# A change to a kernel

A Trainium2 kernel in raw Bass. Each change is traced through the code before it is run; then its result is given, and at the end why.

## The kernel

This version passes the check below. Parts that the changes do not touch are left out, as marked.

~~~python
from contextlib import ExitStack
import concourse.bass as bass
from concourse import mybir
F32 = mybir.dt.float32
BF16 = mybir.dt.bfloat16
F32R = mybir.dt.float32r
I32 = mybir.dt.int32
ALU = mybir.AluOpType
ACT = mybir.ActivationFunctionType
AX = mybir.AxisListType
P = 128
EPS = 1e-5
MASKED = -1e30
def vit_layer(nc, patches_T, tok_wT, tok_b, bq, bk, bv_row, gate_wT, gate_b,
              w1, b1, w3, b3, w2, b2, sw1, sw3, sb13_T, sw2, sb2, out):
    K_IN, TOK = patches_T.shape
    D = tok_wT.shape[1]
    IMG = 36
    KC = K_IN // P
    C = D // P
# ... lines 21 to 33 stand in the diff
    HALVES = [(0, KC // 2), (KC // 2, KC)]
    NT = TOK // P
    TOP = 2
    DT = 3
    R = (TOP * TOK - E) // P + E
# ... lines 39 to 44 left out
    h1_dram = nc.dram_tensor("h1_rows", (TOK, D), F32).ap()
    y_dram = nc.dram_tensor("y_rows", (TOP * TOK + R * P, D), F32).ap()
    with ExitStack() as ctx:
        def sb(name, shape, dt=F32):
            return ctx.enter_context(nc.sbuf_tensor(name, shape, dt))
        def sem(name):
            return ctx.enter_context(nc.semaphore(name))
        with ExitStack() as early:
            def split(name, width):
                return early.enter_context(nc.sbuf_tensor(name, [P, KC, width], F32R))
            w_hi, w_lo = split("w_hi", D), split("w_lo", D)
            patch_hi = [split(f"patch_hi{i}", CH) for i in range(2)]
# ... lines 57 to 63 stand in the diff
        rank = sb("rank", [P, NT, E])
        hot = sb("hot", [P, TOP, NT, E])
# ... lines 66 to 68 left out
        work = sb("work", [P, 6 * HID])
        hidT = sb("hidT", [P, 2, NHC, P])
# ... lines 71 to 79 stand in the diff
        part = sb("part", [P, 1], I32)
        part_f = sb("part_f", [P, 1])
        head_i = sb("head_i", [P, 1], I32)
        head_f = sb("head_f", [P, 1])
        own_head = sb("own_head", [P, HPC])
# ... lines 85 to 89 left out
        eps = sb("eps", [P, 1])
        neg_one = sb("neg_one", [P, 1])
# ... lines 92 to 110 stand in the diff
        xg = gath[:, 0:2 * D].rearrange("p (u d) -> p u d", u=2)
        hsT = gath[:, TOP * NT * D:TOP * NT * D + 2 * NHC * GT].rearrange("p (u m t) -> p u m t", u=2, m=NHC)
        yg = gath[:, 0:TOP * NT * D].rearrange("p (t k d) -> p t k d", t=NT, k=TOP)
        QN = C * HPC * TT
        AN = NH * TT
        VN = NH * 32
        BN = max(2 * (QN + AN + VN), E * H2 + NE * D)
# ... lines 118 to 126 stand in the diff
        mv = sb("mv", [P, 2, 2])
        var_eps = sb("var_eps", [P, 2, 1])
# ... lines 129 to 179 left out
        ps_lo = ctx.enter_context(nc.psum_tensor("ps_lo", [P, 4, 512], F32))
        ps_hi = ctx.enter_context(nc.psum_tensor("ps_hi", [P, 4, 512], F32))
        slice_loaded = [sem(f"slice_loaded{i}") for i in range(len(SLICES))]
        small_loaded = sem("small_loaded")
        patch_loaded = [sem(f"patch_loaded{n}") for n in range(len(CHUNKS))]
# ... lines 185 to 194 left out
        lo_ready = sem("lo_ready")
        pool_lo_ready = sem("pool_lo_ready")
# ... lines 197 to 204 stand in the diff
        av_done = sem("av_done")
        zT_ready = sem("zT_ready")
# ... lines 207 to 212 left out
        h1_stored = sem("h1_stored")
# ... lines 214 to 263 left out
            return t if t < SF else t + R
        LOOP0 = 4
# ... lines 266 to 271 stand in the diff
        def y_bank(t):
            return ps_hi[:, 0 if t % 2 == 1 and t != SF - 1 else 3, 0:D]
        def routed_y_bank(r):
            return ps_hi[:, 0 if isinstance(r, int) and r == R - 1 else 3, 0:D]
        def sum_of(t):
            if t < DT:
                return acc[:, t, :]
            banks = [ps_hi[:, 2]] + [ps_lo[:, i] for i in (2, 3, 0, 1)] + [ps_hi[:, 1]]
            return banks[t - DT][:, 0:D]
        def small_inputs():
            return [(bias_d[:, :], tok_b), (qk[:, 0, :], bq), (qk[:, 1, :], bk),
                    (vrow[:, :], bv_row.partition_broadcast(P)),
# ... lines 284 to 287 left out
        def _(sp):
            s, m = CHUNKS[0]
            for i, (a, b) in enumerate(SLICES):
                sp.dma_start(wT[:, a:b, :],
                             tok_wT[a * P:b * P, :].rearrange("(k p) d -> p k d", p=P)).then_inc(slice_loaded[i], 16)
                sp.dma_start(patch[:, a:b, s:s + m], patches_T[a * P:b * P, s:s + m].rearrange(
                    "(k p) t -> p k t", p=P)).then_inc(slice_loaded[i], 16)
            for n, (s, m) in list(enumerate(CHUNKS))[1:]:
                sp.dma_start(patch[:, :, s:s + m],
                             patches_T[:, s:s + m].rearrange("(k p) t -> p k t", p=P)).then_inc(patch_loaded[n], 16)
                if n == 1:
                    for dst, src in small_inputs():
                        sp.dma_start(dst, src).then_inc(small_loaded, 16)
            full_rows = (HID // P) * P
            sp.dma_start(sb13[:, :, :], sb13_T).then_inc(sbias_loaded, 16)
            for e, (a, c, d) in [(SH, (sw1, sw3, sw2))] + [(e, (w1[e], w3[e], w2[e])) for e in range(E)]:
                for i, w in enumerate((a, c)):
                    sp.dma_start(w13[:, :, e * H2 + i * HID:e * H2 + (i + 1) * HID],
                                 w.rearrange("(c p) n -> p c n", p=P)).then_inc(weights_loaded, 16)
                sp.dma_start(w2s[:, 0:HID // P, e * D:(e + 1) * D],
                             d[0:full_rows, :].rearrange("(c p) n -> p c n", p=P)).then_inc(weights_loaded, 16)
                sp.dma_start(w2s[0:HID - full_rows, NHC - 1, e * D:(e + 1) * D],
                             d[full_rows:HID, :]).then_inc(weights_loaded, 16)
            with sp.Fori(0, NA - 1) as t:
# ... lines 312 to 318 stand in the diff
            sp.wait_ge(h1tr_done, NA)
            sp.dma_start(resid[:, 0:NT, :], h1_dram.rearrange("(t p) d -> p t d", p=P)).then_inc(resid_loaded, 16)
            for i, b in enumerate((b1, b3)):
                sp.dma_start(b13[:, 0:E * H2].rearrange("p (e x) -> p e x", e=E)[:, :, i * HID:(i + 1) * HID],
                             b.partition_broadcast(P)).then_inc(rbias_loaded, 16)
            sp.dma_start(b2b[:, 0:E * D].rearrange("p (e x) -> p e x", e=E),
                         b2.partition_broadcast(P)).then_inc(rbias_loaded, 16)
            sp.wait_ge(y_stored[0], 16 * ((R + 1) // 2))
            sp.wait_ge(y_stored[1], 16 * (R // 2))
            for t in range(NT):
                sp.dma_start(yg[:, t, :, :], y_dram[TOP * t * P:TOP * (t + 1) * P, :].rearrange(
                    "(p k) d -> p k d", k=TOP)).then_inc(yg_loaded[t], 16)
            for i, (a, b) in enumerate(BATCHES):
                sp.wait_ge(final_ready[i], b - a)
                sp.dma_start(out[a * P:b * P, :].rearrange("(t p) d -> p t d", p=P),
                             acc[:, a:b, :]).then_inc(out_stored, 16)
            sp.wait_ge(out_stored, 16 * len(BATCHES))
        @block.gpsimd
        def _(pool):
            chain = [0]
            def link(ins):
                chain[0] += 1
                ins.then_inc(pool_chain, 1)
                pool.wait_ge(pool_chain, chain[0])
            nc.gpsimd.memset(half_neg[:, :], -0.5)
            nc.gpsimd.memset(eps[:, :], EPS)
# ... lines 345 to 351 stand in the diff
            nc.gpsimd.affine_select(out=before[:, :], in_=ones_f[:, :], compare_op=ALU.is_gt, fill=0.0, base=0,
                                    pattern=[[1, P]], channel_multiplier=-1)
# ... lines 354 to 365 stand in the diff
            nc.gpsimd.tensor_copy(iota_b[:, :], iota_row[:, :])
            link(nc.gpsimd.tensor_copy(part_f[:, :], part[:, :]))
            nc.gpsimd.memset(sel[:, NT, :], 0.0).then_inc(consts_ready, 1)
            def inverse_deviation(t, u, rows):
                pool.wait_ge(mv_ready, t + 1)
                nc.gpsimd.tensor_tensor(var_eps[0:rows, u, :], mv[0:rows, u, 1:2], eps[0:rows, :],
                                        ALU.add).then_inc(vareps_ready, 1)
                pool.wait_ge(vareps_ready, t + 1)
                nc.gpsimd.tensor_tensor(rstd[0:rows, u, :], var_eps[0:rows, u, :], half_neg[0:rows, :],
                                        ALU.pow).then_inc(rstd_ready, 1)
# ... lines 376 to 383 stand in the diff
                pool.wait_ge(hi_ready, split_count(n, 1))
# ... lines 385 to 394 stand in the diff
                r = resid[:, g * GRP:(g + 1) * GRP, :]
                nc.gpsimd.tensor_tensor(r, r, b2b[:, SH * D:(SH + 1) * D].unsqueeze(1).broadcast_to([P, GRP, D]),
                                        ALU.add).then_inc(resid_ready, 1)
            def gather(r):
# ... lines 399 to 401 left out
                nc.gpsimd.indirect_dma_start(
                    out=xg[:, r % 2, :], out_offset=None, in_=h1_dram,
                    in_offset=bass.IndirectOffsetOnAxis(ap=idx[:, r:r + 1], axis=0),
                ).then_inc(xg_loaded[r % 2], 16)
            def scatter(r):
                pool.wait_ge(y_ready, SF + r + 1)
                nc.gpsimd.indirect_dma_start(
                    out=y_dram, out_offset=bass.IndirectOffsetOnAxis(ap=dest[:, r:r + 1], axis=0),
# ... lines 410 to 413 left out
            nc.gpsimd.tensor_tensor(ids[:, :, 0:R], in_tile,
                                    part_f[:, :].unsqueeze(1).broadcast_to([P, TOP * NT, R]), ALU.mult)
            for k in range(TOP):
                nc.gpsimd.tensor_tensor(ids[:, k * NT:(k + 1) * NT, R:2 * R], in_tile[:, k * NT:(k + 1) * NT, :],
                                        iota_f[:, 0:NT].unsqueeze(2).broadcast_to([P, NT, R]), ALU.mult)
            nc.gpsimd.tensor_copy(ids[:, NT:2 * NT, 2 * R:3 * R], in_tile[:, NT:2 * NT, :]).then_inc(ids_ready, 1)
            pool.wait_ge(h1_stored, 16 * NA)
# ... lines 421 to 429 left out
            for i, (a, b) in enumerate(BATCHES):
                pool.wait_ge(mv2_ready, b)
                nc.gpsimd.tensor_tensor(var_eps2[:, a:b], mv2[:, a:b, 1], eps[:, :].broadcast_to([P, b - a]),
                                        ALU.add).then_inc(vareps2_ready, 1)
                pool.wait_ge(vareps2_ready, i + 1)
                nc.gpsimd.tensor_tensor(rstd2[:, a:b], var_eps2[:, a:b], half_neg[:, :].broadcast_to([P, b - a]),
                                        ALU.pow).then_inc(rstd2_ready, 1)
                pool.wait_ge(rstd2_ready, i + 1)
                nc.gpsimd.tensor_tensor(nmr2[:, a:b], mv2[:, a:b, 0], rstd2[:, a:b],
                                        ALU.mult).then_inc(nmr2_ready, 1)
                pool.wait_ge(nmr2_ready, 2 * i + 1)
                nc.gpsimd.tensor_tensor(nmr2[:, a:b], nmr2[:, a:b], neg_one[:, :].broadcast_to([P, b - a]),
                                        ALU.mult).then_inc(nmr2_ready, 1)
        @block.scalar
        def _(act):
            def keep_hT(n):
# ... lines 446 to 462 stand in the diff
                nc.scalar.activation(h1T[:, :, bass.ds(t * TT, rows)],
                                     ps_hi[:, 3, 0:C * rows].rearrange("p (c t) -> p c t", c=C),
                                     ACT.Copy).then_inc(h1T_ready, 1)
# ... lines 466 to 470 left out
            for n, (s, m) in list(enumerate(CHUNKS))[1:]:
                act.wait_ge(patch_loaded[n], 16)
                for i, (a, b) in enumerate(HALVES):
                    if n >= 2:
                        act.wait_ge(*((half_done, n - 1) if i == 0 else (embed_done, C * (n - 1))))
                    nc.scalar.activation(patch_hi[n % 2][:, a:b, 0:m], patch[:, a:b, s:s + m],
# ... lines 477 to 495 stand in the diff
                rows, u, m = HC[i % NHC][1], bank_pair(i), i % NHC
                act.wait_ge(sup_done, i + 1)
# ... lines 498 to 502 left out
                nc.scalar.activation(sup1[0:rows, u, :], ps_lo[0:rows, 2 * u, 0:GT], ACT.Identity,
# ... lines 504 to 510 left out
                                     ACT.Silu).then_inc(shid_ready, 1)
            act.wait_ge(sbias_loaded, 16)
# ... lines 513 to 519 stand in the diff
            shared_silu(1)
            for i in range(2, UF):
                shared_up1(i)
                shared_silu(i)
            def keep_xT(r, u):
                act.wait_ge(xtr_done, r + 1)
                if not isinstance(r, int) or r >= 2:
                    act.wait_ge(mm1_done, r - 1)
                nc.scalar.activation(xT[:, u, :], ps_hi[:, 0, 0:C * P], ACT.Copy).then_inc(xT_ready, 1)
            def silu(r, u):
                act.wait_ge(gated_ready, r + 1)
                if not isinstance(r, int) or r >= 2:
                    act.wait_ge(htr_done, r - 1)
                nc.scalar.activation(hid[:, u, :], gated[:, u, :], ACT.Silu).then_inc(hid_ready, 1)
            def keep_hidT(r, u):
                act.wait_ge(htr_done, r + 1)
                if not isinstance(r, int) or r >= 2:
                    act.wait_ge(mm2_done, SF + r - 1)
                nc.scalar.activation(hidT[:, u, 0:NHC - 1, :], ps_hi[:, 1, 0:(NHC - 1) * P], ACT.Copy)
                rows = HC[-1][1]
                nc.scalar.activation(hidT[0:rows, u, NHC - 1, :], ps_hi[0:rows, 1, (NHC - 1) * P:NHC * P],
                                     ACT.Copy).then_inc(hidT_ready, 1)
            def step(r, u):
                if not isinstance(r, int) or r + 1 < R:
                    keep_xT(r + 1, 1 - u)
                if not isinstance(r, int) or r >= 1:
# ... lines 546 to 574 left out
        def _(dve):
            chain = [0]
            def link(ins):
                chain[0] += 1
                ins.then_inc(dve_chain, 1)
                dve.wait_ge(dve_chain, chain[0])
# ... lines 581 to 584 left out
            def rest_of_chunk(n):
                s, m = CHUNKS[n]
# ... lines 587 to 600 left out
            v.tensor_scalar(own_head[:, :], iota_f[:, 0:HPC], head_f[:, :], None, ALU.is_equal)
            v.tensor_scalar(full[:, :], iota_f[:, 0:NT], float(P), None, ALU.mult)
# ... lines 603 to 606 left out
            v.tensor_scalar(vs[:, 0, :], vrow[:, :], 0.0, None, ALU.is_gt)
            link(v.tensor_scalar(vs[:, 1, :], vrow[:, :], 0.0, None, ALU.is_lt))
            link(v.tensor_tensor(sgn[:, 4:6, :], sgn[:, 0:2, :], sgn[:, 2:4, :], ALU.subtract))
            link(v.tensor_tensor(sgn_v[:, :], vs[:, 0, :], vs[:, 1, :], ALU.subtract))
# ... lines 611 to 625 stand in the diff
                dve.wait_ge(tr_done, t + 1)
                if not isinstance(t, int) or t >= 2:
                    dve.wait_ge(av_done, t - 1)
                heads = vt[u][0:rows, :].rearrange("p (h x) -> p h x", x=64)
                for j in range(2):
                    last = v.tensor_tensor(heads[:, :, 48 * j:48 * j + HD],
                                           ps_hi[0:rows, 2, 0:D].rearrange("p (h j x) -> p h j x", j=2, x=HD)[:, :, j, :],
                                           sgn_v[0:rows, :].rearrange("p (h j x) -> p h j x", j=2, x=HD)[:, :, j, :],
                                           ALU.mult)
                last.then_inc(v_ready, 1)
            def residual(t, u, rows):
# ... lines 637 to 645 stand in the diff
                dve.wait_ge(consts_ready, 1)
                dve.wait_ge(stats_ready, t + 1)
                v.bn_aggr(mv[0:rows, u, :], stats[0:rows, u, :]).then_inc(mv_ready, 1)
            def normalise(t, u, rows):
                dve.wait_ge(rstd_ready, t + 1)
# ... lines 651 to 682 stand in the diff
                link(v.tensor_reduce(lmax[:, :], lgp, AX.X, ALU.max))
                v.tensor_tensor(lg[:, :, :], lgp, lmax[:, :].unsqueeze(2).broadcast_to([P, NT, E]),
                                ALU.subtract).then_inc(shifted_ready, 1)
                dve.wait_ge(exp_done, 1)
                link(v.tensor_reduce(lsum[:, :], lex[:, :, :], AX.X, ALU.add))
                link(v.reciprocal(lrec[:, :], lsum[:, :]))
                link(v.tensor_tensor(probs[:, :, :], lex[:, :, :], lrec[:, :].unsqueeze(2).broadcast_to([P, NT, E]),
                                     ALU.mult))
                link(v.tensor_tensor(biased[:, :, :], probs[:, :, :], gb[:, :].unsqueeze(1).broadcast_to([P, NT, E]),
                                     ALU.add))
            def compare():
                other = biased[:, :, :].unsqueeze(2).broadcast_to([P, NT, E, E])
                own = biased[:, :, :].unsqueeze(3).broadcast_to([P, NT, E, E])
                v.tensor_tensor(pair_a[:, :, :, :], other, own, ALU.is_gt)
                link(v.tensor_tensor(pair_b[:, :, :, :], other, own, ALU.is_equal))
            def select():
                link(v.tensor_tensor(pair_b[:, :, :, :], pair_b[:, :, :, :],
                                     tri_i[:, :, :].unsqueeze(1).broadcast_to([P, NT, E, E]), ALU.mult))
                link(v.tensor_tensor(pair_a[:, :, :, :], pair_a[:, :, :, :], pair_b[:, :, :, :], ALU.add))
                link(v.tensor_reduce(rank[:, :, :], pair_a[:, :, :, :], AX.X, ALU.add))
# ... lines 703 to 706 left out
                link(v.tensor_tensor(tmp[:, :, :, :], hot[:, :, :, :],
                                     probs[:, :, :].unsqueeze(1).broadcast_to([P, TOP, NT, E]), ALU.mult))
                v.tensor_reduce(rw[:, :, :], tmp[:, :, :, :], AX.X, ALU.add).then_inc(rw_ready, 1)
            def gate(r, u):
                e = dve.value_load(eid[0:1, bass.ds(r, 1)], min_val=0, max_val=E - 1)
                dve.wait_ge(mm1_done, r + 1)
                if not isinstance(r, int) or r >= 1:
                    dve.wait_ge(gated_ready, r)
                for i, (dst, done) in enumerate(((up1, up1_ready), (up3, up3_ready))):
                    v.tensor_tensor(dst, ps_lo[:, u * 2 + i, 0:HID], b13[:, bass.ds(e * H2 + i * HID, HID)],
                                    ALU.add).then_inc(done, 1)
# ... lines 718 to 723 left out
                v.tensor_tensor(gated[:, u, :], up1, up3, ALU.mult).then_inc(gated_ready, 1)
            def keep_y(r, u):
                dve.wait_ge(mm2_done, SF + r + 1)
                e = dve.value_load(eid[0:1, bass.ds(r, 1)], min_val=0, max_val=E - 1)
                if not isinstance(r, int) or r >= 2:
                    dve.wait_ge(y_stored[u], r // 2 * 16 if isinstance(r, int) else (r - u) * 8)
                v.tensor_tensor(yb[:, u, :], routed_y_bank(r), b2b[:, bass.ds(e * D, D)],
                                ALU.add).then_inc(y_ready, 1)
            def shared_gate(i):
# ... lines 733 to 739 left out
                v.scalar_tensor_tensor(out=sgated[0:rows, u, :], in0=ps_lo[0:rows, 2 * u + 1, 0:GT],
                                       scalar=sb13[0:rows, 1, m:m + 1], in1=sup1[0:rows, u, :],
                                       op0=ALU.add, op1=ALU.mult).then_inc(sgated_ready, 1)
            def keep_shared(t):
                dve.wait_ge(mm2_done, shared_place(t) + 1)
                dve.wait_ge(resid_ready, t // GRP + 1)
                v.tensor_tensor(acc[:, t, :], y_bank(t), resid[:, t, :], ALU.add).then_inc(y_ready, 1)
# ... lines 747 to 750 left out
            def find_slots():
# ... lines 752 to 765 left out
                link(v.tensor_reduce(slot_f[:, :, :], tmp[:, :, :, :], AX.X, ALU.add))
# ... lines 767 to 771 left out
                v.tensor_tensor(in_tile, iota_b[:, 0:R].unsqueeze(1).broadcast_to([P, TOP * NT, R]),
                                hi_b[:, :].unsqueeze(2).broadcast_to([P, TOP * NT, R]),
                                ALU.is_equal).then_inc(in_tile_ready, 1)
            def find_experts():
                link(v.tensor_tensor(tend[:, :], tstart[:, :], ntile[:, :], ALU.add))
                link(v.tensor_tensor(cmp_e[:, :, :], iota_f[:, 0:R].unsqueeze(2).broadcast_to([P, R, E]),
                                     tend[:, :].unsqueeze(1).broadcast_to([P, R, E]), ALU.is_ge))
                link(v.tensor_reduce(eid_f[:, :], cmp_e[:, :, :], AX.X, ALU.add))
                link(v.tensor_scalar(eid_c[:, :], eid_f[:, :], float(E - 1), None, ALU.min))
                v.tensor_copy(eid[:, :], eid_c[:, :]).then_inc(eid_ready, 1)
            def positions(k):
                last = v.tensor_tensor(at_pos[:, k * NT:(k + 1) * NT, :],
                                       iota_b[:, :].unsqueeze(1).broadcast_to([P, NT, P]),
                                       lo_b[:, k * NT:(k + 1) * NT].unsqueeze(2).broadcast_to([P, NT, P]),
# ... lines 786 to 788 left out
            def find_tokens():
                dve.wait_ge(index_done, 1)
                link(v.tensor_copy(idx_f[:, :], ps_hi[:, 2, 0:4 * R]))
                link(v.scalar_tensor_tensor(out=idx_f[:, 0:R], in0=idx_f[:, R:2 * R], scalar=float(P),
                                            in1=idx_f[:, 0:R], op0=ALU.mult, op1=ALU.add))
                dve.wait_ge(spare_ready, 1)
                v.tensor_copy(idx[:, :], idx_f[:, 0:R]).then_inc(idx_ready, 1)
            def find_rows():
                link(v.scalar_tensor_tensor(out=dest_f[:, :], in0=idx_f[:, 0:R], scalar=float(TOP),
                                            in1=idx_f[:, 2 * R:3 * R], op0=ALU.mult, op1=ALU.add))
                link(v.tensor_tensor(dest_f[:, :], dest_f[:, :], spare[:, :], ALU.subtract))
                link(v.tensor_tensor(dest_f[:, :], dest_f[:, :], idx_f[:, 3 * R:4 * R], ALU.mult))
                link(v.tensor_tensor(dest_f[:, :], dest_f[:, :], spare[:, :], ALU.add))
# ... lines 802 to 808 stand in the diff
            shared_gate(2)
            select()
# ... lines 811 to 832 left out
            with dve.Fori(LOOP0, LOOP1 - 1, 2) as r:
# ... lines 834 to 843 left out
            def combine(t):
                dve.wait_ge(yg_loaded[t], 16)
                dve.wait_ge(y_ready, shared_place(t) + 1)
                for k, done in enumerate((mix0_ready, mix_ready)):
                    v.scalar_tensor_tensor(out=acc[:, t, :], in0=yg[:, t, k, :], scalar=rw[:, k, t:t + 1],
                                           in1=acc[:, t, :], op0=ALU.mult, op1=ALU.add).then_inc(done, 1)
# ... lines 850 to 856 left out
            def finish(i):
                dve.wait_ge(rstd2_ready, i + 1)
                for t in range(NT - 2, NT):
                    v.tensor_scalar(acc[:, t, :], sum_of(t), mv2[:, t, 0:1], rstd2[:, t:t + 1],
                                    ALU.subtract, ALU.mult).then_inc(final_ready[i], 1)
# ... lines 862 to 870 left out
        def _(pe):
            mm = nc.tensor.matmul
            def embed(n):
                s, m = CHUNKS[n]
                if n >= 2:
                    pe.wait_ge(hT_ready, C * (n - 1))
                for i, (a, b) in enumerate(SLICES if n == 0 else HALVES):
# ... lines 878 to 882 left out
                    for c in range(C):
                        for k in range(a, b):
                            ws = [w[:, k, c * P:(c + 1) * P] for w in (w_hi, w_lo)]
                            ps = [x[n % 2][:, k, 0:m] for x in (patch_hi, patch_lo)]
                            for j, (x, y) in enumerate(((1, 0), (0, 0), (0, 1))):
                                last = mm(ps_hi[:, (n % 2) * C + c, 0:m], ws[x], ps[y],
                                          start=(k == 0 and j == 0), stop=(k == KC - 1 and j == 2))
                        if b == KC:
                            last.then_inc(embed_done, 1)
# ... lines 892 to 929 stand in the diff
                pe.wait_ge(zT_ready, t + 1)
                if t >= 1:
                    pe.wait_ge(h1_ready, t)
                for c in range(C):
                    last = nc.tensor.transpose(ps_hi[0:rows, 1, c * P:(c + 1) * P],
                                               zT[:, u, c * rows:(c + 1) * rows], ident[:, :])
                last.then_inc(ztr_done, 1)
            def h1_transpose(t, rows):
                pe.wait_ge(h1_ready, t + 1)
                if not isinstance(t, int) or t >= 1:
                    pe.wait_ge(h1T_ready, t)
                for c in range(C):
                    last = nc.tensor.transpose(ps_hi[:, 3, c * rows:(c + 1) * rows],
                                               htok[0:rows, bass.ds(t, 1), c * P:(c + 1) * P], ident[0:rows, 0:rows])
                last.then_inc(h1tr_done, 1)
            def logits(t):
                pe.wait_ge(h1T_ready, t + 1)
                lo, hi = t * TT // P, (TOK if t == NA - 1 else (t + 1) * TT) // P
                for k in range(lo, hi):
                    for c in range(C):
                        last = mm(ps_hi[:, 2, D + k * E:D + (k + 1) * E], h1T[:, c, k * P:(k + 1) * P], gwT[:, c, :],
# ... lines 951 to 953 left out
            def x_transpose(r, u):
                if isinstance(r, int) and r == 0:
                    pe.wait_ge(y_ready, SF - 2)
                pe.wait_ge(xg_loaded[u], 16 * (r // 2 + 1) if isinstance(r, int) else (r - u + 2) * 8)
                if not isinstance(r, int) or r >= 1:
                    pe.wait_ge(xT_ready, r)
                for c in range(C):
                    last = nc.tensor.transpose(ps_hi[:, 0, c * P:(c + 1) * P],
                                               xg[:, u, c * P:(c + 1) * P], ident[:, :])
                last.then_inc(xtr_done, 1)
            def up(r, u):
                e = pe.value_load(eid[0:1, bass.ds(r, 1)], min_val=0, max_val=E - 1)
# ... lines 966 to 970 left out
                for i in range(2):
                    for c in range(C):
                        last = mm(ps_lo[:, u * 2 + i, 0:HID], xT[:, u, c * P:(c + 1) * P],
                                  w13[:, c, bass.ds(e * H2 + i * HID, HID)], start=(c == 0), stop=(c == C - 1))
                last.then_inc(mm1_done, 1)
            def hid_transpose(r, u):
                pe.wait_ge(hid_ready, r + 1)
                if not isinstance(r, int) or r >= 1:
                    pe.wait_ge(hidT_ready, r)
                for j, (s, m) in enumerate(HC):
                    last = nc.tensor.transpose(ps_hi[0:m, 1, j * P:(j + 1) * P], hid[:, u, s:s + m], ident[:, :])
                last.then_inc(htr_done, 1)
            def down(r, u):
                e = pe.value_load(eid[0:1, bass.ds(r, 1)], min_val=0, max_val=E - 1)
                pe.wait_ge(hidT_ready, r + 1)
                if isinstance(r, int) and r == R - 1:
# ... lines 987 to 989 left out
                for j, (s, m) in enumerate(HC):
                    last = mm(routed_y_bank(r), hidT[0:m, u, j, :], w2s[0:m, j, bass.ds(e * D, D)],
                              start=(j == 0), stop=(j == NHC - 1))
                last.then_inc(mm2_done, 1)
            def step(r, u):
                up(r, u)
                if not isinstance(r, int) or r + 1 < R:
                    x_transpose(r + 1, 1 - u)
                if not isinstance(r, int) or r >= 1:
                    hid_transpose(r - 1, 1 - u)
                if not isinstance(r, int) or r >= 2:
                    down(r - 2, u)
            def shared_up(i, halves=(0, 1)):
# ... lines 1003 to 1009 stand in the diff
                    pe.wait_ge(gated_ready, R - 1 + i - UF)
                for j in halves:
                    at = SH * H2 + j * HID + s
                    for c in range(C):
                        last = mm(ps_lo[0:rows, 2 * u + j, 0:GT], w13[:, c, at:at + rows],
# ... lines 1015 to 1017 left out
            def shared_down(t):
# ... lines 1019 to 1022 left out
                elif t == 1:
                    pe.wait_ge(zT_ready, NA)
# ... lines 1025 to 1032 left out
                for j, (s, m) in enumerate(HC):
                    last = mm(y_bank(t), hsT[0:m, g % 2, j, x:x + P], w2s[0:m, j, SH * D:(SH + 1) * D],
                              start=(j == 0), stop=(j == NHC - 1))
                last.then_inc(mm2_done, 1)
            def prefix():
                pe.wait_ge(sel_ready, 1)
                mm(ps_hi[:, 2, 0:(NT + 1) * E], before[:, :], sel[:, :, :], start=True, stop=False)
                for t in range(NT):
                    last = mm(ps_hi[:, 2, (t + 1) * E:(NT + 1) * E].rearrange("p (t e) -> p t e", e=E), ones_bf[:, :],
                              sel[:, t, :].unsqueeze(1).broadcast_to([P, NT - t, E]), start=False, stop=(t == NT - 1))
                last.then_inc(prefix_done, 1)
            def slot_tokens():
                pe.wait_ge(at_pos_ready, 1)
                pe.wait_ge(ids_ready, 1)
                for i in range(TOP * NT):
                    last = mm(ps_hi[:, 2, 0:4 * R], at_pos[:, i, :], ids[:, i, :], start=(i == 0),
                              stop=(i == TOP * NT - 1))
# ... lines 1050 to 1056 stand in the diff
            scores(1, TT)
            pe.wait_ge(hT_ready, C * len(CHUNKS))
            to_tokens(0, TT)
            for t in range(NA):
# ... lines 1061 to 1070 left out
                if t >= 1:
                    z_transpose(t - 1, (t - 1) % 2, TT)
                attend(t, t % 2, rows[t])
# ... lines 1074 to 1086 stand in the diff
            shared_up(3)
            shared_down(0)
# ... lines 1089 to 1108 left out
            with pe.Fori(LOOP0, LOOP1 - 1, 2) as r:
# ... lines 1110 to 1113 left out
            def begin_sum(t):
                pe.wait_ge(y_ready, shared_place(t) + 1)
                mm(sum_of(t), ident[:, :], acc[:, t, :], start=True, stop=False)
            def end_sum(t):
                pe.wait_ge(yg_loaded[t], 16)
                for k in range(TOP):
                    last = mm(sum_of(t), diag[:, t - DT, k, :], yg[:, t, k, :], start=False, stop=(k == TOP - 1))
# ... lines 1121 to 1140 left out
def kernel(**inputs):
# ... lines 1142 to 1145 left out
    B, C, H, W = a["x"].shape
    PS = 16
    h, w = H // PS, W // PS
    D = a["tok_W"].shape[0]
# ... lines 1150 to 1171 left out
~~~

## The check

Each version is built for the chip and then run in the instruction-level simulator with its race detector on. The run must end, and the outputs must be finite and agree with the reference within bounds. A version can fail by a data race, a semaphore race, a deadlock, NaN or inf, wrong values, a read of memory that it has not written, or a refusal by the build. The simulator fills memory that was never written with NaN and refuses most reads of bytes that still belong to an earlier tile.

## Change 1, to the kernel above

~~~diff
--- before.py
+++ after.py
@@ -21,13 +21,13 @@
     NH, HD = 16, 16
     HPC = P // HD
     GROUPS = P // 32
-    BH = 4
     E, _, HID = w1.shape
     SH = E
     NE = E + 1
-    TT = 3 * IMG
-    NA = -(-TOK // TT)
-    LAST = TOK - (NA - 1) * TT
+    TI = 2
+    TT = TI * IMG
+    PL = P // TI
+    NA = TOK // TT
     CH = 8 * IMG
     CHUNKS = [(s, min(CH, TOK - s)) for s in range(0, TOK, CH)]
     SLICES = [(0, 1), (1, KC // 2), (KC // 2, KC)]
@@ -57,7 +57,6 @@
             patch_lo = [split(f"patch_lo{i}", CH) for i in range(2)]
         htok = sb("htok", [P, NA, D])
         h1T = sb("h1T", [P, C, TOK])
-        zT = sb("zT", [P, 2, C * TT])
         lex = sb("lex", [P, NT, E])
         probs = sb("probs", [P, NT, E])
         biased = sb("biased", [P, NT, E])
@@ -71,9 +70,8 @@
         yb = sb("yb", [P, 2, D])
         ident = sb("ident", [P, P])
         ident_bf = sb("ident_bf", [P, P], BF16)
-        zeros_tt = sb("zeros_tt", [TT, TT])
-        mask_f = sb("mask_f", [TT, TT])
-        mask_bf = sb("mask_bf", [TT, TT], BF16)
+        zeros = sb("zeros", [P, IMG])
+        mask_bf = sb("mask_bf", [P, IMG], BF16)
         before = sb("before", [P, P], BF16)
         ones_bf = sb("ones_bf", [P, P], BF16)
         ones_f = sb("ones_f", [P, P])
@@ -92,19 +90,17 @@
         wT = sb("wT", [P, KC, D])
         bias_d = sb("bias_d", [P, C])
         qk = sb("qk", [P, 2, C])
-        vrow = sb("vrow", [P, D])
         sgn = sb("sgn", [P, 6, C])
         sgn_qk = sb("sgn_qk", [P, C])
         sel_qk = sb("sel_qk", [P, C, HPC])
-        vs = sb("vs", [P, 2, D])
-        sgn_v = sb("sgn_v", [P, D])
         gwT = sb("gwT", [P, C, E])
         gb = sb("gb", [P, E])
         w13 = sb("w13", [P, C, NE * H2])
         w2s = sb("w2s", [P, NHC, NE * D])
-        hT_acc = sb("hT_acc", [P, C * TOK])
+        hT_acc = sb("hT_acc", [P, C * TOK // IMG * PL])
         hT = hT_acc[:, :].rearrange("p (c t) -> p c t", c=C)
-        acc = hT_acc[:, :].rearrange("p (t d) -> p t d", t=NT)
+        hT_images = hT_acc[:, :].rearrange("p (c i s) -> p c i s", c=C, s=PL)
+        acc = hT_acc[:, 0:NT * D].rearrange("p (t d) -> p t d", t=NT)
         resid = htok
         gath = sb("gath", [P, KC * TOK])
         patch = gath[:, :].rearrange("p (k t) -> p k t", k=KC)
@@ -118,9 +114,13 @@
         scratch = sb("scratch", [P, BN])
         sb13 = sb("sb13", [P, 2, NHC])
         qx = [scratch[:, i * QN:(i + 1) * QN].rearrange("p (c h t) -> p c h t", c=C, h=HPC) for i in range(2)]
-        att = [scratch[:, 2 * QN + i * AN:2 * QN + (i + 1) * AN].rearrange("p (b x) -> p b x", b=NH // BH)
-               for i in range(2)]
+        att = [scratch[:, 2 * QN + i * AN:2 * QN + (i + 1) * AN].rearrange("p (h t) -> p h t", h=NH) for i in range(2)]
         vt = [scratch[:, 2 * (QN + AN) + i * VN:2 * (QN + AN) + (i + 1) * VN] for i in range(2)]
+        spare_at = 2 * (QN + AN + VN)
+        vrow = scratch[:, spare_at:spare_at + D]
+        vs = scratch[:, spare_at + D:spare_at + 3 * D].rearrange("p (i d) -> p i d", i=2)
+        sgn_v = scratch[:, spare_at + 3 * D:spare_at + 4 * D]
+        zT = scratch[:, spare_at + 4 * D:spare_at + 4 * D + 2 * C * TT].rearrange("p (u x) -> p u x", u=2)
         b13 = scratch[:, 0:E * H2]
         b2b = scratch[:, E * H2:E * H2 + NE * D]
         stats = sb("stats", [P, 2, 6])
@@ -197,8 +197,12 @@
         half_done = sem("half_done")
         hT_ready = sem("hT_ready")
         q_ready = sem("q_ready")
+        sel_ready_qk = sem("sel_ready_qk")
         scores_done = sem("scores_done")
         sig_done = sem("sig_done")
+        q1_ready = sem("q1_ready")
+        hT_cleared = sem("hT_cleared")
+        att_cleared = sem("att_cleared")
         tr_done = sem("tr_done")
         vt_cleared = sem("vt_cleared")
         v_ready = sem("v_ready")
@@ -266,6 +270,11 @@
         LOOP1 = R - 1
         def split_count(n, i):
             return 2 * (i + 1) if n == 0 else 2 * len(SLICES) + 2 * (n - 1) + i + 1
+        def query_operands(t, u, c):
+            shape = [P, HPC, TI, IMG]
+            return (qx[u][:, c, :, :].rearrange("p h (i q) -> p h i q", i=TI),
+                    hT_images[:, c, bass.ds(t * TI, TI), 0:IMG].unsqueeze(1).broadcast_to(shape),
+                    sel_qk[:, c, :].unsqueeze(2).unsqueeze(3).broadcast_to(shape))
         POOL_FROM = 2
         def bank_pair(i):
             return (i + 1) % 2 if i < UF else (i - UF + 1) % 2
@@ -312,7 +321,7 @@
                 sp.wait_ge(h1_ready, t + 1)
                 sp.dma_start(h1_dram[bass.ds(t * TT, TT), :], htok[0:TT, bass.ds(t, 1), :]).then_inc(h1_stored, 16)
             sp.wait_ge(h1_ready, NA)
-            sp.dma_start(h1_dram[(NA - 1) * TT:TOK, :], htok[0:LAST, NA - 1, :]).then_inc(h1_stored, 16)
+            sp.dma_start(h1_dram[(NA - 1) * TT:TOK, :], htok[0:TT, NA - 1, :]).then_inc(h1_stored, 16)
             sp.wait_ge(av_done, NA)
             sp.dma_start(b2b[:, SH * D:(SH + 1) * D], sb2.partition_broadcast(P)).then_inc(sb2_loaded, 16)
             sp.wait_ge(h1_stored, 16 * NA)
@@ -345,7 +354,7 @@
             nc.gpsimd.memset(neg_one[:, :], -1.0)
             nc.gpsimd.iota(part[:, :], [[0, 1]], base=0, channel_multiplier=1)
             nc.gpsimd.iota(iota_row[:, :], [[1, P]], base=0, channel_multiplier=0)
-            nc.gpsimd.memset(zeros_tt[:, :], 0.0)
+            nc.gpsimd.memset(zeros[:, :], 0.0)
             link(nc.gpsimd.memset(ones_f[:, :], 1.0))
             nc.gpsimd.affine_select(out=ident[:, :], in_=ones_f[:, :], compare_op=ALU.is_equal, fill=0.0, base=0,
                                     pattern=[[-1, P]], channel_multiplier=1)
@@ -354,12 +363,8 @@
             nc.gpsimd.affine_select(out=tri_i[:, :, :], in_=ones_f[:, 0:E * E].rearrange("p (e j) -> p e j", e=E),
                                     compare_op=ALU.is_gt, fill=0.0, base=0,
                                     pattern=[[1, E], [-1, E]], channel_multiplier=0)
-            link(nc.gpsimd.affine_select(out=mask_f[:, :], in_=zeros_tt[:, :], compare_op=ALU.is_ge, fill=MASKED,
-                                         base=0, pattern=[[1, TT]], channel_multiplier=-1))
-            link(nc.gpsimd.affine_select(out=mask_bf[:, :].rearrange("p (a q) -> p a q", q=IMG),
-                                         in_=mask_f[:, :].rearrange("p (a q) -> p a q", q=IMG),
-                                         compare_op=ALU.is_ge, fill=MASKED, base=0,
-                                         pattern=[[-IMG, TT // IMG], [0, IMG]], channel_multiplier=1))
+            link(nc.gpsimd.affine_select(out=mask_bf[:, :], in_=zeros[:, :], compare_op=ALU.is_ge, fill=MASKED,
+                                         base=0, pattern=[[1, IMG]], channel_multiplier=-1))
             nc.gpsimd.tensor_copy(ident_bf[:, :], ident[:, :])
             nc.gpsimd.tensor_copy(ones_bf[:, :], ones_f[:, :])
             nc.gpsimd.tensor_copy(iota_f[:, :], iota_row[:, :])
@@ -376,8 +381,17 @@
             nc.gpsimd.iota(idx[:, :], [[P, R]], base=TOP * TOK, channel_multiplier=1).then_inc(pool_chain, 1)
             pool.wait_ge(pool_chain, chain[0] + 1)
             nc.gpsimd.tensor_copy(spare[:, :], idx[:, :]).then_inc(spare_ready, 1)
+            nc.gpsimd.memset(hT_images[:, :, :, IMG:PL], 0.0).then_inc(hT_cleared, 1)
             for i in range(2):
                 nc.gpsimd.memset(vt[i][:, :], 0.0).then_inc(vt_cleared, 1)
+                nc.gpsimd.memset(att[i][:, :, :], 0.0).then_inc(att_cleared, 1)
+            def second_queries(t, u):
+                pool.wait_ge(sel_ready_qk, 1)
+                pool.wait_ge(hT_ready, C if isinstance(t, int) and t < 2 else C * len(CHUNKS))
+                if not isinstance(t, int) or t >= 2:
+                    pool.wait_ge(scores_done, t * C - C)
+                nc.gpsimd.tensor_tensor(*query_operands(t, u, 1), ALU.mult).then_inc(q1_ready, 1)
+            second_queries(0, 0)
             a, b = HALVES[1]
             for n, (s, m) in list(enumerate(CHUNKS))[POOL_FROM:]:
                 pool.wait_ge(patch_loaded[n], 16)
@@ -385,10 +399,15 @@
                 pool.wait_ge(embed_done, C * (n - 1))
                 nc.gpsimd.tensor_tensor(patch_lo[n % 2][:, a:b, 0:m], patch[:, a:b, s:s + m],
                                         patch_hi[n % 2][:, a:b, 0:m], ALU.subtract).then_inc(pool_lo_ready, 1)
-            with pool.Fori(0, NA - 2, 2) as t:
-                inverse_deviation(t, 0, TT)
-                inverse_deviation(t + 1, 1, TT)
-            inverse_deviation(NA - 1, 0, LAST)
+                second_queries(n - 1, n - 1 & 1)
+            with pool.Fori(1, NA - 4, 2) as t:
+                second_queries(t + 2, 1)
+                inverse_deviation(t - 1, 0, TT)
+                second_queries(t + 3, 0)
+                inverse_deviation(t, 1, TT)
+            second_queries(NA - 1, 1)
+            for t in range(NA - 4, NA):
+                inverse_deviation(t, t % 2, TT)
             pool.wait_ge(sb2_loaded, 16)
             pool.wait_ge(resid_loaded, 16)
             for g in range(NT // GRP):
@@ -446,17 +465,19 @@
                 s, m = CHUNKS[n]
                 for c in range(C):
                     act.wait_ge(embed_done, C * n + c + 1)
-                    nc.scalar.activation(hT[:, c, s:s + m], ps_hi[:, (n % 2) * C + c, 0:m], ACT.Identity,
+                    nc.scalar.activation(hT_images[:, c, s // IMG:(s + m) // IMG, 0:IMG],
+                                         ps_hi[:, (n % 2) * C + c, 0:m].rearrange("p (i q) -> p i q", q=IMG),
+                                         ACT.Identity,
                                          bias=bias_d[:, c:c + 1]).then_inc(hT_ready, 1)
             def sigmoid(t, u, rows):
                 if not isinstance(t, int) or t >= 2:
                     act.wait_ge(av_done, t - 1)
-                banks = NH // BH // C
-                for c in range(C):
-                    act.wait_ge(scores_done, t * C + c + 1)
+                act.wait_ge(scores_done, t * C + C)
+                for i in range(TI):
+                    keys, queries = slice(i * PL, i * PL + IMG), slice(i * IMG, (i + 1) * IMG)
                     nc.scalar.activation(
-                        att[u][0:rows, c * banks:(c + 1) * banks, 0:BH * rows],
-                        ps_lo[0:rows, c * banks:(c + 1) * banks, 0:BH * rows],
+                        att[u][keys, :, queries].rearrange("p (c h) q -> p c h q", c=C),
+                        ps_lo[keys, C * u:C * (u + 1), 0:HPC * IMG].rearrange("p c (h q) -> p c h q", h=HPC),
                         ACT.Sigmoid).then_inc(sig_done, 1)
             def keep_h1T(t, rows):
                 act.wait_ge(h1tr_done, t + 1)
@@ -477,19 +498,21 @@
                                          ACT.Copy).then_inc(hi_ready, 1)
                 if n == 1:
                     act.wait_ge(small_loaded, 16 * len(small_inputs()))
+                    act.wait_ge(hT_cleared, 1)
                 keep_hT(n - 1)
+            act.wait_ge(att_cleared, 2)
             sigmoid(0, 0, TT)
             keep_hT(len(CHUNKS) - 1)
             sigmoid(1, 1, TT)
             sigmoid(2, 0, TT)
-            with act.Fori(2, NA - 4, 2) as t:
+            with act.Fori(2, NA - 3, 2) as t:
                 sigmoid(t + 1, 1, TT)
                 keep_h1T(t - 2, TT)
                 sigmoid(t + 2, 0, TT)
                 keep_h1T(t - 1, TT)
             sigmoid(NA - 2, 1, TT)
             keep_h1T(NA - 5, TT)
-            sigmoid(NA - 1, 0, LAST)
+            sigmoid(NA - 1, 0, TT)
             keep_h1T(NA - 4, TT)
             keep_h1T(NA - 3, TT)
             def shared_up1(i):
@@ -513,7 +536,7 @@
             shared_up1(0)
             keep_h1T(NA - 2, TT)
             shared_up1(1)
-            keep_h1T(NA - 1, LAST)
+            keep_h1T(NA - 1, TT)
             act.wait_ge(shifted_ready, 1)
             nc.scalar.activation(lex[:, :, :], lg[:, :, :], ACT.Exp).then_inc(exp_done, 1)
             shared_silu(0)
@@ -611,15 +634,12 @@
             link(v.tensor_tensor(sgn_qk[:, :], sgn[:, 4, :], sgn[:, 5, :], ALU.mult))
             for c in range(C):
                 last = v.tensor_scalar(sel_qk[:, c, :], own_head[:, :], sgn_qk[:, c:c + 1], None, ALU.mult)
-            link(last)
-            def queries(t, u, rows):
-                for c in range(C):
-                    if not isinstance(t, int) or t >= 2:
-                        dve.wait_ge(scores_done, t * C - (C - c) - 1)
-                    v.tensor_tensor(qx[u][:, c, :, 0:rows],
-                                    hT[:, bass.ds(c, 1), bass.ds(t * TT, rows)].broadcast_to([P, HPC, rows]),
-                                    sel_qk[:, c, :].unsqueeze(2).broadcast_to([P, HPC, rows]),
-                                    ALU.mult).then_inc(q_ready, 1)
+            last.then_inc(sel_ready_qk, 1)
+            dve.wait_ge(sel_ready_qk, 1)
+            def queries(t, u):
+                if not isinstance(t, int) or t >= 2:
+                    dve.wait_ge(scores_done, t * C - C - 1)
+                v.tensor_tensor(*query_operands(t, u, 0), ALU.mult).then_inc(q_ready, 1)
             def values(t, u, rows):
                 if isinstance(t, int) and t == 0:
                     dve.wait_ge(vt_cleared, 2)
@@ -637,9 +657,9 @@
                 dve.wait_ge(av_done, t + 1)
                 if not isinstance(t, int) or t >= 2:
                     dve.wait_ge(ztr_done, t - 1)
-                v.tensor_tensor(zT[:, u, 0:C * rows].rearrange("p (c t) -> p c t", c=C),
-                                ps_hi[:, 0, 0:C * rows].rearrange("p (c t) -> p c t", c=C),
-                                hT[:, :, bass.ds(t * TT, rows)], ALU.add).then_inc(zT_ready, 1)
+                v.tensor_tensor(zT[:, u, :].rearrange("p (c i q) -> p c i q", c=C, i=TI),
+                                ps_hi[:, 0, 0:C * TT].rearrange("p (c i q) -> p c i q", c=C, i=TI),
+                                hT_images[:, :, bass.ds(t * TI, TI), 0:IMG], ALU.add).then_inc(zT_ready, 1)
             def moments(t, u, rows):
                 dve.wait_ge(ztr_done, t + 1)
                 v.bn_stats(stats[0:rows, u, :], ps_hi[0:rows, 1, 0:D]).then_inc(stats_ready, 1)
@@ -651,32 +671,31 @@
                 v.tensor_scalar(htok[0:rows, bass.ds(t, 1), :], ps_hi[0:rows, 1, 0:D],
                                 mv[0:rows, u, 0:1], rstd[0:rows, u, :], ALU.subtract,
                                 ALU.mult).then_inc(h1_ready, 1)
-            def tile(t, u, rows, next_rows, after_rows=TT):
-                if after_rows:
-                    queries(t + 2, u, after_rows)
-                if next_rows:
-                    values(t + 1, 1 - u, next_rows)
+            def tile(t, u, ahead=2):
+                if ahead == 2:
+                    queries(t + 2, u)
+                if ahead:
+                    values(t + 1, 1 - u, P)
                 if not isinstance(t, int) or t >= 1:
                     moments(t - 1, 1 - u, TT)
-                residual(t, u, rows)
+                residual(t, u, TT)
                 if not isinstance(t, int) or t >= 1:
                     normalise(t - 1, 1 - u, TT)
             rest_of_chunk(2)
             dve.wait_ge(hT_ready, C)
-            queries(0, 0, TT)
+            queries(0, 0)
             rest_of_chunk(3)
-            queries(1, 1, TT)
+            queries(1, 1)
             dve.wait_ge(hT_ready, C * len(CHUNKS))
-            values(0, 0, TT)
-            tile(0, 0, TT, TT)
-            with dve.Fori(1, NA - 5, 2) as t:
-                tile(t, 1, TT, TT)
-                tile(t + 1, 0, TT, TT)
-            tile(NA - 4, 1, TT, TT)
-            tile(NA - 3, 0, TT, TT, LAST)
-            tile(NA - 2, 1, TT, LAST, 0)
-            tile(NA - 1, 0, LAST, 0, 0)
-            moments(NA - 1, 0, LAST)
+            values(0, 0, P)
+            tile(0, 0)
+            with dve.Fori(1, NA - 4, 2) as t:
+                tile(t, 1)
+                tile(t + 1, 0)
+            tile(NA - 3, 1)
+            tile(NA - 2, 0, 1)
+            tile(NA - 1, 1, 0)
+            moments(NA - 1, 1, TT)
             def softmax():
                 dve.wait_ge(logits_done, 1)
                 lgp = ps_hi[:, 2, D:D + NT * E].rearrange("p (t e) -> p t e", e=E)
@@ -802,7 +821,7 @@
                 v.tensor_copy(dest[:, :], dest_f[:, :]).then_inc(dest_ready, 1)
             dve.wait_ge(sbias_loaded, 16)
             shared_gate(0)
-            normalise(NA - 1, 0, LAST)
+            normalise(NA - 1, 1, TT)
             shared_gate(1)
             softmax()
             compare()
@@ -892,38 +911,38 @@
                         elif b == KC // 2 and c == C - 1:
                             last.then_inc(half_done, 1)
             def scores(t, rows):
-                for b in range(NH // BH):
-                    c, h = b * BH // HPC, b * BH % HPC
-                    if h == 0:
-                        pe.wait_ge(q_ready, C * t + c + 1)
-                        if t >= 1:
-                            pe.wait_ge(sig_done, C * (t - 1) + c + 1)
-                    bank = ps_lo[0:rows, b, 0:BH * rows].rearrange("p (h q) -> p h q", h=BH)
-                    mm(bank, ident_bf[0:rows, 0:rows],
-                       mask_bf[0:rows, 0:rows].unsqueeze(1).broadcast_to([rows, BH, rows]), start=True, stop=False)
-                    last = mm(bank, hT[:, c, t * TT:t * TT + rows], qx[t % 2][:, c, h:h + BH, 0:rows],
-                              start=False, stop=True)
-                    if h + BH == HPC:
-                        last.then_inc(scores_done, 1)
+                if t >= 2:
+                    pe.wait_ge(sig_done, TI * (t - 1))
+                for c in range(C):
+                    pe.wait_ge((q_ready, q1_ready)[c], t + 1)
+                    banks = [ps_lo[i * PL:i * PL + IMG, C * (t % 2) + c, 0:HPC * IMG].rearrange(
+                        "p (h q) -> p h q", h=HPC) for i in range(TI)]
+                    for i in range(TI):
+                        mm(banks[i], ident_bf[:, 0:IMG], mask_bf[:, :].unsqueeze(1).broadcast_to([P, HPC, IMG]),
+                           start=True, stop=False)
+                    for i in range(TI):
+                        at = (t * TI + i) * PL
+                        last = mm(banks[i], hT[:, c, at:at + IMG], qx[t % 2][:, c, :, i * IMG:(i + 1) * IMG],
+                                  start=False, stop=True)
+                    last.then_inc(scores_done, 1)
             def to_tokens(t, rows):
                 if t >= 1:
                     pe.wait_ge(v_ready, t)
                 for c in range(C):
-                    last = nc.tensor.transpose(ps_hi[0:rows, 2, c * P:(c + 1) * P], hT[:, c, bass.ds(t * TT, rows)],
+                    last = nc.tensor.transpose(ps_hi[:, 2, c * P:(c + 1) * P], hT[:, c, t * P:(t + 1) * P],
                                                ident[:, :])
                 last.then_inc(tr_done, 1)
             def attend(t, u, rows):
                 pe.wait_ge(v_ready, t + 1)
                 if t >= 1:
                     pe.wait_ge(zT_ready, t)
+                pe.wait_ge(sig_done, TI * (t + 1))
                 for c in range(C):
-                    pe.wait_ge(sig_done, C * t + c + 1)
                     for j in range(2):
                         for g in range(GROUPS):
                             h = (c * GROUPS + g) * 2 + j
-                            x = h % BH * rows
                             last = mm(ps_hi[32 * g:32 * g + 32, 0, c * rows:(c + 1) * rows],
-                                      vt[u][0:rows, h * 32:(h + 1) * 32], att[u][0:rows, h // BH, x:x + rows],
+                                      vt[u][:, h * 32:(h + 1) * 32], att[u][:, h, :],
                                       start=(j == 0), stop=(j == 1))
                 last.then_inc(av_done, 1)
             def z_transpose(t, u, rows):
@@ -1003,7 +1022,7 @@
                 g, m, u = i // NHC, i % NHC, bank_pair(i)
                 s, rows = HC[m]
                 if i < 2:
-                    pe.wait_ge(sig_done, C * NA)
+                    pe.wait_ge(sig_done, TI * NA)
                 elif i < UF:
                     pe.wait_ge(sgated_ready, i - 1)
                 else:
@@ -1050,7 +1069,7 @@
                 last.then_inc(index_done, 1)
             for n in range(len(CHUNKS) - 1):
                 embed(n)
-            rows = [TT] * (NA - 1) + [LAST]
+            rows = [TT] * NA
             pe.wait_ge(consts_ready, 1)
             scores(0, TT)
             embed(len(CHUNKS) - 1)
@@ -1074,13 +1093,13 @@
                 if t >= 2:
                     h1_transpose(t - 2, TT)
             shared_up(0, [1])
-            z_transpose(NA - 1, (NA - 1) % 2, LAST)
+            z_transpose(NA - 1, (NA - 1) % 2, TT)
             pe.wait_ge(v_ready, NA)
             logits(NA - 4)
             h1_transpose(NA - 2, TT)
             logits(NA - 3)
             shared_up(1)
-            h1_transpose(NA - 1, LAST)
+            h1_transpose(NA - 1, TT)
             logits(NA - 2)
             logits(NA - 1)
             shared_up(2)
~~~

### Trace

1. Hunks in order.
 - Constants: BH and LAST go. TI=2, TT=72, PL=64, NA=TOK//TT.
 - Buffers: zT, vrow, vs and sgn_v move into `scratch`; zeros and mask_bf become [P, IMG]; hT_acc gets 64 columns per image; acc is cut from its front; att is [h, t].
 - Semaphores: sel_ready_qk, q1_ready, hT_cleared and att_cleared are new.
 - `query_operands` is a 4-D multiply over qx, hT_images and sel_qk.
 - SP: the last h1 store takes TT rows.
 - Pool: one mask select, pad and att memsets, `second_queries`, a new loop and tail.
 - ACT: keep_hT writes per image; sigmoid runs per image on ps_lo banks 2u and 2u+1; its loop bound becomes NA-3; `LAST` becomes TT.
 - DVE: queries does c=0 only; new tile signature, loop and tail.
 - PE: scores at output partitions 0 and 64, transposes over 128 columns, attend over K=128, counts TI*NA.

2. Sizes. `rest_of_chunk(2)` and `rest_of_chunk(3)` end the chunk list, so there are four chunks of 8*36=288. TOK must be a multiple of 36 and of 128 to fit that, so TOK=1152, NT=9. This agrees with DT=3 plus six banks in `sum_of`. C=2. The old NA was 11 with LAST=72; the new NA is 16, which is even.

3. `Fori` end. `with sp.Fori(0, NA - 1) as t:` is followed by a separate store of tile NA-1 and a wait for 16*NA, so the end is exclusive.

4. Mask and scores legality. Does the new mask matmul fit? Contraction is 128, M=36 from `ident_bf[:, 0:IMG]`, N=8*36=288, within one 512-column bank. Outputs start at partition 0 or 64, which are quadrant starts. `ident_bf` columns 0..35 pick mask rows 0..35; the other rows contribute 0 times a finite -1e30. Two `start=True` groups in one bank lie in different quadrants (0-1 and 2-3), and the Trainium skill's PSUM text clears bits per bank and quadrant, so they do not disturb each other.

5. Scratch. QN=2*8*72=1152, AN=16*72=1152, VN=512, so spare_at=5632 and zT ends at 5632+1024+288=6944 floats. BN is max(5632, E*H2+NE*D). The line giving H2 and the value of E are not printed, so whether the second term reaches 6944 is left undecided.

6. Pool and DVE queries. Pool runs second_queries(0), then (1) at n=2 and (2) at n=3. `Fori(1, 12, 2)` has t=1,3,...,11: queries 3..14, inverse_deviation 0..11; the tail adds query 15 in slot 1 and deviations 12..15. DVE: tile(0), loop t=1..11 covers 1..12, then 13 in slot 1, 14 in slot 0, 15 in slot 1. queries(t) waits for scores_done 2t-3, the c=0 count of tile t-2; Pool waits for 2t-2, its c=1 count. For t=2 these are 1 and 2. Both engines agree with an even NA.

7. First-touch of pads. att and vt are zeroed by Pool, with `act.wait_ge(att_cleared, 2)` before sigmoid(0) and vt_cleared before values(0). The hT pads are zeroed before ACT passes `hT_cleared`, and the transposes come after `hT_ready`. Those reads find written bytes.

8. ACT loop, by hand for NA=16. sigmoid(0,0), (1,1), (2,0) come first. `with act.Fori(2, NA - 3, 2) as t` is Fori(2,13,2): t=2,4,...,12.
 - t=2: sigmoid(3,1), keep_h1T(0), sigmoid(4,0), keep_h1T(1).
 - t=6: sigmoid(7,1), keep 4, sigmoid(8,0), keep 5.
 - t=12: sigmoid(13,1), keep 10, sigmoid(14,0), keep 11. Here sig_done can reach 30 and h1T_ready 12.
 Next comes the unchanged tail: `sigmoid(NA - 2, 1, TT)` is sigmoid(14,1), `keep_h1T(NA - 5, TT)` is keep 11, `sigmoid(NA - 1, 0, TT)` is sigmoid(15,0), then keep 12 and 13. Tile 14 and h1T tile 11 are done twice, and slots 1 and 0 are swapped against PE's `attend(t, t % 2, ...)`. With the old odd NA=11 the loop ended at sigmoid 8 and the tail fitted.

9. Could another NA rescue it? An odd NA fits this ACT tail but breaks DVE's tail: NA=15 gives loop tiles 1..10 and then tile 12. The two engines cannot both be right.

10. Does the extra keep 11 collide? It waits only for h1tr_done >= 12, met already by the first keep 11, then reads ps_hi bank 3. PE's `h1_transpose(12)` waits for h1_ready 13 and `pe.wait_ge(h1T_ready, t)` = 12, which the first keep 11 supplied. PE can therefore write ps_hi[:, 3] while the second keep 11 reads it. DVE's normalise(12) needs z_transpose(12), which runs in PE trip 13, and does not depend on the second keep. No printed wait orders write and read. The Trainium skill's PSUM page makes two engines on one bank and quadrant a collision, and the chip does not arbitrate.

11. Does sigmoid(15,0) collide? It waits for av_done >= 14 (attend 0..13) and scores_done 32, then writes att[0]. attend(14) reads att[0] after sig_done 30, which the loop's sigmoid(14,0) gave. av_done 15 is not waited for, so the write is unordered with attend(14)'s reads.

12. Counts after that. sigmoid(14,1) raises sig_done to 32, so `pe.wait_ge(sig_done, TI * NA)` in shared_up is met before sigmoid(15,0), whose reads of ps_lo banks 0 and 1 may meet shared_up's matmuls. h1T_ready also runs one ahead: transpose 13 may pass at 13 before keep 12 has read bank 3.

13. Deadlock instead? Every wait is >= and the duplicates only add increments. sigmoid(14,1)'s own waits, av_done 13 and scores_done 30, were already met by the loop's sigmoid(14,0). keep 12 and 13 wait for transposes that PE can issue. Nothing on the printed lines stalls.

14. Other values. The second keep 11 may also put tile 12's transpose into h1T tile 11, and the routing would then be wrong; that is a consequence of the same unordered access. `logits(t)` has empty k ranges for some tiles, such as t=0 (72//128=0), but its final tile has k=8; the increment's condition is on unprinted lines.

15. Weighing. The undecided scratch size in step 5 would be a build refusal, but no printed number shows it. The ACT tail fault follows from printed lines alone, and its missing ordering holds on every schedule. The forecast is a data race: the repeated keep_h1T(11) against h1_transpose(12) in PSUM bank 3, with sigmoid(15,0) against attend(14) close behind.

Verdict before the run: it fails with a data race (chance of passing: 4 in 100).

### Result

The version failed with a data race.

~~~text
PsumBankConflict: PSUM bank conflict (core 0): Activation READ(ps_lo) and the earlier PE WRITE(ps_lo) both use PSUM bank 2, partitions 0-31, and nothing orders them: the earlier instruction is PE instruction #583 and engine Activation is only synchronized with PE instructions through #580.
Prior Instruction I-2372 :  PE Matmult out=[dt.float32@ps_lo_set+1024:[[2048, 36], [1, 288]]] in=[dt.float32@scratch_set+1152:[[7936, 128], [72, 8], [1, 36]], dt.float32@hT_acc_set+1920:[[4096, 128], [1, 36]]] start_tensor_calc=False stop_tensor_calc=True tile_size=(128, 64) tile_position=(0, 0) 
Current Instruction I-639 : ACT Activation wait:S[scores_done]>=30 out=[dt.float32@scratch_set+3456:[[7936, 36], [72, 16], [1, 36]]] in=[dt.float32@ps_lo_set+1024:[[2048, 36], [512, 2], [1, 288]], 0, 1, 0] func=ActivationFunctionType.Sigmoid  update:S[sig_done]++1
~~~

## Trying a fix

Step 8 found the fault. `scores_done>=30`, bank 2 and offset 3456 (`att[1]`) identify the tail's `sigmoid(14,1)`; PE #583 reads `hT` from 1920=30*64, so it is `scores(15)`. The tail must start at tile 15, slot 1, without `keep_h1T(11)`.

~~~diff
--- before.py
+++ after.py
@@ -511,7 +511,5 @@
                 sigmoid(t + 2, 0, TT)
                 keep_h1T(t - 1, TT)
-            sigmoid(NA - 2, 1, TT)
-            keep_h1T(NA - 5, TT)
-            sigmoid(NA - 1, 0, TT)
+            sigmoid(NA - 1, 1, TT)
             keep_h1T(NA - 4, TT)
             keep_h1T(NA - 3, TT)
~~~

ACT now performs each sigmoid 0 to 15 once in its parity slot, then keeps 12 and 13. `sig_done` ends at 32 and `h1T_ready` at 16, so PE's waits again name the right reads and no wait lacks its increment. The message's row length 7936 covers the 6944 floats of scratch. The remaining risk is a later fault in the shared or routed part, which the failed run did not reach, or on left-out lines. Chance of passing: 85 in 100.

The patched version passed the check.

The run confirms that a tail starting at tile 15, slot 1, leaves no race in the simulator and gives values within bounds; it was not run on a chip. The patch cures the fault: each tile's sigmoid runs once, in the slot that PE uses. It adds no wait and gives up nothing of the change. It also takes out the second `keep_h1T(11)`, which no run tested alone.

## Why change 1 failed

The deciding rule is an ordering per PSUM bank and quadrant, from the message and the Trainium skill's PSUM page: accesses by two engines to one bank and quadrant need an order between them. A sigmoid's wait for 2t+2 scores covers tile t only, while `scores(t + 1)` fills the other pair. `sigmoid(14,1)` waits for tile 14's scores but reads banks 2 and 3, which `scores(15)` writes after waiting, of ACT's sigmoids, only for `sig_done` 28. Before the change an odd NA of 11 ended ACT's loop at tile 8, so the tail's tiles 9 and 10 followed in their own slots.

A run on the chip could be harmed: by that page, a TensorE write and a ScalarE read meeting in one bank and quadrant raise an error and can return wrong data. By the code, att[1] is filled without waiting for tile 15's scores (chip: not run).

The trace in hindsight. The forecast was right. Step 8 decided it: "Tile 14 and h1T tile 11 are done twice", with the slots swapped. Step 15 is false in its ranking, "the repeated keep_h1T(11) against h1_transpose(12) in PSUM bank 3": sigmoid(14,1) precedes that keep on ACT, and the reported clash is in ps_lo bank 2. Step 13 saw that call's waits already met but did not ask which banks it reads. Step 5's doubt is settled: the scratch stride is 7936 floats, above 6944. Step 2's TOK=1152 and C=2 agree with the hT_acc stride of 4096 (2*1152/36*64). Step 12 is false about `shared_up`: `shared_up(0)` writes banks 2 and 3, and `shared_up(1)`, which writes banks 0 and 1, follows h1_transpose(14), whose wait for h1T_ready 14 needs keep 12, which ACT runs after sigmoid(15,0). The other pairs in steps 10 to 12 are not named by any run; the patched version has none of them, since the second keep 11, sigmoid(15,0) and the extra `sig_done` and `h1T_ready` increments are gone.

To carry over. When a change alters a tile count or the bounds of a loop that takes two tiles a trip, unroll each engine's loop and tail separately; for every leftover call list the bank pair it reads, whether its wait covers the last tile written there, and whether the next write there waits for it.
